# Attention probability transposes moved from the tensor engine to DMA transposes on the sync queue, with the buffers, lags, strip loads and early projection work rearranged to suit

A Trainium2 kernel in raw Bass for eight cores, reviewed for correctness before it was run.

## The reference

~~~python
import numpy as np
import jax
import jax.numpy as jnp
def _softmax(x, axis=-1):
    return jax.nn.softmax(x, axis=axis)
def _gelu(x):
    return jax.nn.gelu(x, approximate=True)
def _silu(x):
    return jax.nn.silu(x)
def _sigmoid(x):
    return jax.nn.sigmoid(x)
def _layernorm(x, axis=-1, eps=1e-5):
    m = jnp.mean(x, axis=axis, keepdims=True)
    v = jnp.var(x, axis=axis, keepdims=True)
    return (x - m) / jnp.sqrt(v + eps)
def _scatter_add(tgt, idx, src, axis=0):
    return tgt.at[idx].add(src)
def _segment_sum(src, seg, n):
    return jax.ops.segment_sum(src, seg, n)
kernel_name = 'mk_sandwich_d1_jaxref_2048_fb4429'
def setup_inputs(seed: int = 0):
    np.random.seed(seed)
    _w = jnp.asarray
    def _L0_attn_setup():
        import jax, jax.numpy as jnp
        import numpy as np
        DIM = 2048
        HEADS = 32
        WINDOW = 8
        B = 4
        N = 197
        def _local_mask(w, n):
            i = jnp.arange(n)[:, None]
            j = jnp.arange(n)[None, :]
            d = jnp.abs(i - j).astype(jnp.float32)
            in_win = (j >= i - w) & (j < i + w)
            return jnp.where(in_win, (w - d / 2.0) / w, 0.0)
        key = jax.random.key(seed)
        k1, k2, k3, k4 = jax.random.split(key, 4)
        x = jax.random.normal(k1, (B, N, DIM), dtype=jnp.float32)
        qkv_w = jax.random.normal(k2, (3 * DIM, DIM), dtype=jnp.float32) * 0.02
        proj_w = jax.random.normal(k3, (DIM, DIM), dtype=jnp.float32) * 0.02
        proj_b = jax.random.normal(k4, (DIM,), dtype=jnp.float32) * 0.02
        return {'x': x, 'qkv_w': qkv_w, 'proj_w': proj_w, 'proj_b': proj_b}
    _L0_attn_in = _L0_attn_setup()
    def _L0_ffn_setup():
        import jax, jax.numpy as jnp
        import numpy as np
        D_IN = 2048
        D_OUT = 2048
        EPS = 1e-05
        key = jax.random.key(seed)
        k_x, k_w = jax.random.split(key)
        x = jax.random.normal(k_x, (8, 2048, D_IN), dtype=jnp.float32)
        weight = jax.random.normal(k_w, (D_OUT, D_IN), dtype=jnp.float32)
        gamma = jnp.ones((D_OUT,), dtype=jnp.float32)
        beta = jnp.zeros((D_OUT,), dtype=jnp.float32)
        ln_weight = jnp.ones((D_IN,), dtype=jnp.float32)
        ln_bias = jnp.zeros((D_IN,), dtype=jnp.float32)
        return {'x': x, 'weight': weight, 'gamma': gamma, 'beta': beta, 'ln_weight': ln_weight, 'ln_bias': ln_bias}
    _L0_ffn_in = _L0_ffn_setup()
    _d = {
        "L0_attn_x": _L0_attn_in["x"],
        "L0_attn_qkv_w": _L0_attn_in["qkv_w"],
        "L0_attn_proj_w": _L0_attn_in["proj_w"],
        "L0_attn_proj_b": _L0_attn_in["proj_b"],
        "L0_ffn_weight": _L0_ffn_in["weight"],
        "L0_ffn_gamma": _L0_ffn_in["gamma"],
        "L0_ffn_beta": _L0_ffn_in["beta"],
        "L0_ffn_ln_weight": _L0_ffn_in["ln_weight"],
        "L0_ffn_ln_bias": _L0_ffn_in["ln_bias"],
    }
    _x0 = _d["L0_attn_x"]
    _d["L0_attn_x"] = jax.random.normal(jax.random.fold_in(jax.random.key(seed), 1), (1, 8192, 2048), dtype=_x0.dtype)
    del _x0
    return _d
def reference(L0_attn_x, L0_attn_qkv_w, L0_attn_proj_w, L0_attn_proj_b, L0_ffn_weight, L0_ffn_gamma, L0_ffn_beta, L0_ffn_ln_weight, L0_ffn_ln_bias):
    def _L0_attn_ref(x, qkv_w, proj_w, proj_b):
        import jax, jax.numpy as jnp
        import numpy as np
        DIM = 2048
        HEADS = 32
        WINDOW = 8
        B = 4
        N = 197
        def _local_mask(w, n):
            i = jnp.arange(n)[:, None]
            j = jnp.arange(n)[None, :]
            d = jnp.abs(i - j).astype(jnp.float32)
            in_win = (j >= i - w) & (j < i + w)
            return jnp.where(in_win, (w - d / 2.0) / w, 0.0)
        Bb, Nn, C = x.shape
        H = HEADS
        hd = C // H
        scale = hd ** (-0.5)
        qkv = (x @ qkv_w.T).reshape(Bb, Nn, 3, H, hd).transpose(2, 0, 3, 1, 4)
        q, k, v = (qkv[0], qkv[1], qkv[2])
        attn = jnp.einsum('bhnd,bhmd->bhnm', q, k) * scale
        m = _local_mask(WINDOW, Nn)
        attn = jnp.where(m != 0.0, attn * m, -jnp.inf)
        attn = jax.nn.softmax(attn, axis=-1)
        out = jnp.einsum('bhnm,bhmd->bhnd', attn, v)
        out = out.transpose(0, 2, 1, 3).reshape(Bb, Nn, C)
        return out @ proj_w.T + proj_b
    def _L0_ffn_ref(x, weight, gamma, beta, ln_weight, ln_bias):
        import jax, jax.numpy as jnp
        import numpy as np
        D_IN = 2048
        D_OUT = 2048
        EPS = 1e-05
        mean = jnp.mean(x, axis=-1, keepdims=True)
        var = jnp.mean(jnp.square(x - mean), axis=-1, keepdims=True)
        xn = (x - mean) * jax.lax.rsqrt(var + EPS) * ln_weight + ln_bias
        quant_w = jnp.sign(weight)
        scale = jnp.max(jnp.abs(weight))
        out = jnp.einsum('bsk,ok->bso', xn, quant_w)
        return out * scale * gamma + beta
    x = L0_attn_x
    x = x + _layernorm(_L0_attn_ref(_layernorm(x, axis=-1), L0_attn_qkv_w, L0_attn_proj_w, L0_attn_proj_b), axis=-1)
    x = x + _layernorm(_L0_ffn_ref(_layernorm(x, axis=-1), L0_ffn_weight, L0_ffn_gamma, L0_ffn_beta, L0_ffn_ln_weight, L0_ffn_ln_bias), axis=-1)
    return x
~~~

## The kernel before

This version passed the check below.

Parts that the change does not touch are left out, as marked.

~~~python
import numpy as np
import ml_dtypes
import concourse.bass as bass
import concourse.mybir as mybir
from concourse.bass_utils import run_bass_kernel_spmd
F32 = mybir.dt.float32
BF16 = mybir.dt.bfloat16
FP8 = mybir.dt.float8e4
U8 = mybir.dt.uint8
AF = mybir.ActivationFunctionType
ALU = mybir.AluOpType
AX = mybir.AxisListType
D = 2048
HD = 64
NCORES = 8
OWN = 1024
HALO = 8
NT = 8
TOK = OWN + 2 * HALO
KWIN = 144
KG = 347
SW = NT * KWIN
PSTEP = 5 * 128
NEG = -1.0e30
EPS = 1e-5
SEQ = 8192
NB = 512
HALFW = 8 * NB
FULLW = 16 * NB
VROW = 8 * 128
V_ITEMS = ([(0, vt) for vt in range(8)] + [(0, 8)] + [(1, vt) for vt in range(8)]
           + [(2, vt) for vt in range(8)] + [(2, 8)] + [(3, vt) for vt in range(8)])
STEPS = 64
LAG_S = 3
LAG_T = LAG_S + 3
QUERIES = 2 * KWIN
ACT_APPLIES = (0, 5, 7)
LEAD = 1
FFN0 = 1 + NT - LEAD
SLOTS = FFN0 + NT
NBANK = 6
HS = 1024
ATT_STRIPS = 27
class Count:
    def __init__(self, nc, name):
        self.sem = nc.alloc_semaphore(name)
# ... lines 47 to 51 left out
def build_program():
    nc = bass.Bass("TRN2", target_bir_lowering=False)
    x_hbm = nc.dram_tensor("x_shard", [OWN + 2 * HALO, D], F32, kind="ExternalInput").ap()
    qk_strips = nc.dram_tensor("qk_strips", [32, 128, 16, 128], F32, kind="ExternalInput").ap()
    v_w = nc.dram_tensor("v_w", [4, 128, FULLW], F32, kind="ExternalInput").ap()
    proj_wt = nc.dram_tensor("proj_wt", [4, 128, FULLW], F32, kind="ExternalInput").ap()
    ffn_wt = nc.dram_tensor("ffn_wt", [D, D], F32, kind="ExternalInput").ap()
    bias_bc = nc.dram_tensor("bias_bc", [3, 128, D], F32, kind="ExternalInput").ap()
    lnwb_bc = nc.dram_tensor("lnwb_bc", [2, 128, D], BF16, kind="ExternalInput").ap()
    masks = nc.dram_tensor("masks", [2, 128, SW], BF16, kind="ExternalInput").ap()
    ident_in = nc.dram_tensor("ident", [128, 128], BF16, kind="ExternalInput").ap()
    y_hbm = nc.dram_tensor("y_scratch", [OWN, D], F32, kind="Internal").ap()
    sc_scr = nc.dram_tensor("sc_scr", [1], F32, kind="Internal").ap()
    out_hbm = nc.dram_tensor("out", [OWN, D], F32, kind="ExternalOutput").ap()
    def sem(name):
        return nc.alloc_semaphore(name)
    base = (nc.sbuf_base + 63) // 64 * 64
    at_small = base
    at_attn = at_small + 2624
    at_lnp = at_attn + 32 * OWN
    at_wp = at_lnp + 8192
    at_lnT = at_wp + 32768
    at_v = at_lnT + 32 * TOK
    at_f = at_v + 16 * VROW * 2
    size_f = 69760
    nc.alloc_sbuf_tensor("arena", [128, at_f + size_f - nc.sbuf_base], U8)
    def place(name, cols, dtype, at, rows=128):
        return nc.alloc_sbuf_tensor_at(name, [rows, cols], dtype, offset=at)
    ident = place("identb", 128, BF16, at_small)
    rolled = place("rolledb", 128, BF16, at_small + 256)
    tst = place("tst", NT * 16, F32, at_small + 512)
    amaxc = place("amaxc", 32, F32, at_small + 1024)
    bnst = place("bnst", 9 * 24, F32, at_small + 1152)
    mv = place("mv", 9 * 4, F32, at_small + 2016)
    soft = place("soft", 48, F32, at_small + 2176)
    scalev = place("scalev", 1, F32, at_small + 2368)
    colmax = place("colmax", 1, F32, at_small + 2400)
    srow = place("srow", 1, F32, at_small + 2432, rows=1)
    epsv = place("epsv", 1, F32, at_small + 2464)
    eps2 = place("eps2", 1, F32, at_small + 2496)
    attnT = place("attnT", 16 * OWN, BF16, at_attn)
    vwbf = place("vwbf", 2 * FULLW, BF16, at_attn)
    projb = place("projb", D, F32, at_lnp)
    warm = place("warm", 1, F32, at_small + 2592)
    fin = place("fin", 16, F32, at_small + 2528)
    Wp = place("Wp", 4 * FULLW, BF16, at_wp)
    xbuf = place("xbuf", 3 * D, F32, at_wp)
    xbuf3 = place("xbuf3", D, F32, at_f)
    xbuf4 = place("xbuf4", D, F32, at_f + 40960)
    xhalo = place("xhalo", D, F32, at_f + 51840, rows=2 * HALO)
    lnbf = place("lnbf", 2 * D, BF16, at_wp + 24576)
    lnT = place("lnT", 16 * TOK, BF16, at_lnT)
    VTOK = place("VTOK", 16 * VROW, BF16, at_v)
    Wf = place("Wf", 16 * VROW * 2, FP8, at_v)
    fwstage = place("fwstage", 2 * HS, F32, at_f)
    wbf = place("wbf", 4 * D, BF16, at_f + 8192)
    Vt = place("Vt", 16 * 4 * 128, BF16, at_f + 24576)
    KTz = place("KTz", 4 * TOK, BF16, at_f + 40960)
    pstrip = place("pstrip", 2 * PSTEP, BF16, at_f + 49280)
    vhal = place("vhal", NB, F32, at_f + 60032, rows=64)
    QT = place("QT", 2 * OWN, BF16, at_f + 51840)
    tstrip = place("tstrip", 12 * KWIN, F32, at_f + 55936)
    ptbuf = place("ptbuf", 8 * 128, BF16, at_f + 62848)
    ptail = place("ptail", 2 * 64, BF16, at_f + 64896)
    maskm = place("maskm", SW, BF16, at_f + 65152)
    maskb = place("maskb", SW, BF16, at_f + 67456)
    lnw = place("lnw", D, BF16, at_f + 8192)
    lnb = place("lnb", D, BF16, at_f + 12288)
    ymid = place("ymid", D, F32, at_f + 49152)
    junk = place("junk", D, BF16, at_f + 65536)
    xre = place("xre", D, F32, at_f + 16384)
    abuf = place("abuf", 3 * D, F32, at_f + 24576)
    xnb = place("xnb", 2 * D, BF16, at_f + 57344)
    gam = place("gam", D, F32, at_wp)
    bet = place("bet", D, F32, at_wp + 8192)
    fbuf = place("fbuf", 3 * D, F32, at_wp + 16384)
    ybuf = place("ybuf", 2 * D, F32, at_wp + 40960)
    attnT3 = attnT[:].rearrange("p (k c) -> p k c", c=OWN)
    lnT3 = lnT[:].rearrange("p (k c) -> p k c", c=TOK)
    VTOK4 = VTOK[:].rearrange("p (h t c) -> p h t c", t=8, c=128)
    Vt4 = Vt[:].rearrange("p (h s c) -> p h s c", s=4, c=128)
    banks = [nc.alloc_psum_tensor(f"bank{i}", [128, NB], F32) for i in range(8)]
    vbanks = banks[0:4]
    tpx = [banks[4][:].bitcast(BF16), banks[5][:].bitcast(BF16)]
    qkbanks = banks[0:3]
    sbanks = banks[3:5]
    tbank = banks[5][:].bitcast(BF16)
    obank = banks[6]
    mbanks = [banks[7], banks[2], banks[0], banks[1], banks[3], banks[4]]
    tpe = [banks[5][:].bitcast(BF16), banks[6][:].bitcast(BF16)]
    ident_in_sem = sem("ident_in")
    consts = sem("consts")
    var_ready = sem("x_var_ready")
    padded = sem("padded")
    x_in = [sem(f"x_in{u}") for u in range(9)]
    rstd_ready = sem("x_rstd_ready")
# ... lines 148 to 167 left out
    def x_applied(u):
        count = len([i for i in range(u + 1) if (i in ACT_APPLIES) == (u in ACT_APPLIES)])
        return (applied_s if u in ACT_APPLIES else applied_v), count
    def ls(u):
# ... lines 172 to 186 left out
    def v_evacuated(n):
        count = len([i for i in range(n + 1) if v_by_dve(i) == v_by_dve(n)])
        return (v_evv if v_by_dve(n) else v_evs), count
    groups = [(0, 8, 512), (1, 0, KG), (1, KG, KG), (0, 520, 512), (1, 2 * KG, TOK - 2 * KG)]
# ... lines 191 to 196 left out
    k_evs = sem("k_evacuated_s")
    mask_in = [sem("maskm_in"), sem("maskb_in")]
    score_mm = sem("score_mm")
    masked = sem("masked")
    biased = sem("biased")
    maxed = sem("maxed")
    exped = sem("exped")
    recip = sem("recip")
    normed = sem("normed")
    p_tr = sem("p_transposed")
    p_ev = sem("p_evacuated")
    o_mm = sem("o_mm")
    o_evv = sem("o_evacuated_v")
    o_evs = sem("o_evacuated_s")
    fw_in = [sem("f_w_in0"), sem("f_w_in1")]
    signed = sem("f_signed")
    amaxed = sem("f_amaxed")
    def step(g):
        return 0 <= g < STEPS
    def wslot(n):
        return wbf[:, (n % 4) * D:(n % 4 + 1) * D]
# ... lines 218 to 220 left out
        return KTz[:, (ph % 2) * 2 * TOK:(ph % 2 + 1) * 2 * TOK].rearrange("p (h c) -> p h c", c=TOK)
    def ts(g):
        return tstrip[:, (g % 3) * 4 * KWIN:(g % 3 + 1) * 4 * KWIN]
    def ts3(g):
        return ts(g).rearrange("p (u c) -> p u c", c=KWIN)
    def pu(g):
        return pstrip[:, (g % 2) * PSTEP:(g % 2) * PSTEP + 512].rearrange("p (u c) -> p u c", c=128)
    def p_ends(g):
        return pstrip[:, (g % 2) * PSTEP + 512:(g % 2 + 1) * PSTEP]
    def pt(g):
        return ptbuf[:, (g % 2) * 512:(g % 2 + 1) * 512]
    def pt_end(g, i):
        return ptail[64 * i:64 * i + 64, (g % 2) * 64 + 32 * i:(g % 2) * 64 + 32 * i + 32].rearrange(
            "p (h c) -> p h c", c=16)
    def window(mask_, g, i):
        b = 2 * (g % 4) + i
        return mask_[:, b * KWIN:(b + 1) * KWIN][:, None, :].broadcast_to([128, 2, KWIN])
    def neg_max(g):
        return soft[:, (g % 4) * 12:(g % 4) * 12 + 4]
    def total(g):
# ... lines 241 to 243 left out
    def done_groups(G, half):
        return [n for n in range(5 * STEPS // 4) if step(G) and (16 * n + 15) // 10 == 2 * G + half]
    def o_out(g, h2):
        ph, i = divmod(g, 4)
        return (attnT[h2 * 64:h2 * 64 + 64, ph * OWN + 256 * i:ph * OWN + 256 * i + 256]
                .rearrange("p (b c) -> p b c", c=128),
                obank[h2 * 64:h2 * 64 + 64, :].rearrange("p (b h c) -> p b h c", h=2, c=128)[:, :, h2, :])
    def fw_strip(i):
        return ffn_wt[(i // 2) * 128:(i // 2 + 1) * 128, (i % 2) * HS:(i % 2 + 1) * HS]
    def fw_slot(i):
        return fwstage[:, (i % 2) * HS:(i % 2 + 1) * HS]
    def fw_sign(i):
        return Wf[:, (i // 2) * 2 * VROW + (i % 2) * HS:(i // 2) * 2 * VROW + (i % 2 + 1) * HS]
    def att_strip(G):
        kc, odd = divmod(G - 11, 4)
        i = 2 * kc + odd // 2
        return i if kc >= 0 and odd % 2 == 0 and i < ATT_STRIPS else None
    lead = [("p", t_, ng) for t_, ng in ((0, 0), (0, 1), (1, 0), (1, 1), (2, 0), (2, 1), (0, 2), (0, 3))]
    rest = [("p", t_, ng) for t_ in range(LEAD, NT) for ng in range(4) if ("p", t_, ng) not in lead]
    ffn = [("f", t_, ng) for t_ in range(NT) for ng in range(4)]
    order = lead + rest + ffn
    gidx = {g: i for i, g in enumerate(order)}
    early = [(i, kc) for i in range(4) for kc in range(14)]
    wp_in = [sem(f"p_w_in{ng}") for ng in range(4)]
    projb_in = sem("projb_in")
    lnp_in = [sem("lnw_in"), sem("lnb_in")]
    gb_in = [sem("gam_in"), sem("bet_in")]
    bank_mm = sem("t_bank_mm")
    evacd = sem("t_evacd")
    xre_in = sem("t_xre_in")
    a_sq = sem("t_a_sq")
    a_var = sem("t_a_var")
# ... lines 276 to 323 left out
    def tail_strips(s):
        return range(ATT_STRIPS + 3 * (s - 1), min(32, ATT_STRIPS + 3 * s)) if s >= 1 else range(0)
    def job(j):
        return 0 <= j < NT
    def turned(s):
        return s - 3 if job(s - 3) else None
    with nc.Block() as blk:
        @blk.sync
        def _(q):
            q.dma_start(out=xhalo[0:8, :], in_=x_hbm[0:8, :]).then_inc(x_in[0], 16)
            q.dma_start(out=xhalo[8:16, :], in_=x_hbm[OWN + HALO:OWN + 2 * HALO, :]).then_inc(x_in[0], 16)
            q.dma_start(out=ident[:], in_=ident_in).then_inc(ident_in_sem, 16)
            q.wait_ge(*x_applied(7))
            q.wait_ge(*x_applied(8))
            q.dma_start(out=maskm[:], in_=masks[0]).then_inc(mask_in[0], 16)
            q.dma_start(out=maskb[:], in_=masks[1]).then_inc(mask_in[1], 16)
            q.dma_start(out=projb[:], in_=bias_bc[0]).then_inc(projb_in, 16)
            for i in range(32):
                if i >= 2:
                    q.wait_ge(signed, i - 1)
                    q.wait_ge(amaxed, i - 1)
                q.dma_start(out=fw_slot(i), in_=fw_strip(i)).then_inc(fw_in[i % 2], 16)
            q.wait_ge(all_max, 1)
            q.dma_start(out=sc_scr[None, :], in_=srow[:]).then_inc(max_out, 16)
            q.wait_ge(max_out, 16)
            q.dma_start(out=scalev[:], in_=sc_scr[None, :].to_broadcast((128, 1))).then_inc(max_in, 16)
            q.wait_ge(bank_mm, gidx[("p", NT - 1, 3)] + 1)
            q.dma_start(out=gam[:], in_=bias_bc[1]).then_inc(gb_in[0], 16)
            q.dma_start(out=bet[:], in_=bias_bc[2]).then_inc(gb_in[1], 16)
            for t_ in range(NT):
# ... lines 354 to 362 left out
        def _(g_):
# ... lines 364 to 380 left out
            def bias(g, i):
                g_.wait_ge(masked, 2 * g + i + 1)
                g_.tensor_add(ts3(g)[:, 2 * i:2 * i + 2, :], ts3(g)[:, 2 * i:2 * i + 2, :],
                              window(maskb, g, i)).then_inc(biased, 1)
            load_x(1)
            load_x(2)
# ... lines 387 to 398 left out
            g_.wait_ge(vt_clear, 1)
            for n in range(len(V_ITEMS)):
                if n == 9:
                    g_.wait_ge(tile_mm, 9)
# ... lines 403 to 420 left out
            for G in range(STEPS + LAG_T):
                g, r_ = G - LAG_S, G - LAG_S - 2
                if step(G) and G % 4 in (1, 2) and 1 <= G // 4 < 15:
                    load_strip(2 * (G // 4 + 1) + G % 4 - 1)
                if G == STEPS:
                    g_.wait_ge(group_mm, 5 * STEPS // 4)
                    load_proj(2)
                    load_proj(3)
                    g_.dma_start(out=xre[:], in_=x_hbm[HALO:HALO + 128, :]).then_inc(xre_in, 16)
                    g_.dma_start(out=lnw[:], in_=lnwb_bc[0]).then_inc(lnp_in[0], 16)
                    g_.dma_start(out=lnb[:], in_=lnwb_bc[1]).then_inc(lnp_in[1], 16)
                if step(r_):
                    g_.wait_ge(recip, r_ + 1)
                    if r_ >= 2:
                        g_.wait_ge(p_tr, r_ - 1)
                    g_.tensor_mul(p_ends(r_).rearrange("p (u c) -> p u c", c=32)[:, :, 0:16], ts3(r_)[:, :, 128:KWIN],
                                  rtotal(r_)[:, :, None].broadcast_to([128, 4, 16]))
                    g_.tensor_mul(pu(r_), ts3(r_)[:, :, 0:128],
                                  rtotal(r_)[:, :, None].broadcast_to([128, 4, 128])).then_inc(normed, 1)
                if step(g):
                    bias(g, 0)
                    bias(g, 1)
            for s_ in range(1, SLOTS + 1):
                if s_ == 4:
# ... lines 445 to 459 left out
            for i in range(3):
                g_.wait_ge(out_done[i], 16 * len(range(i, NT - 1, 3)))
        @blk.tensor
        def _(t):
            def x_transposes(u):
                t.wait_ge(*x_applied(u))
                rows = x_rows(u)
                for half in range(2):
                    if u:
                        t.wait_ge(tx_v if half == 0 else tx_s, u)
                    for k8 in range(8):
                        kc = half * 8 + k8
                        last = t.transpose(tpx[half][:, k8 * 128:k8 * 128 + rows],
                                           ls(u)[0:rows, kc * 128:(kc + 1) * 128], ident[0:rows, 0:rows])
                    last.then_inc(half_tx, 1)
            def v_bank_free(n):
                if n >= 4:
# ... lines 477 to 479 left out
            def v_tile(n, k0, k1):
                ng, vt = V_ITEMS[n]
                if k0 == 0:
                    if vt == 0 and ng:
                        t.wait_ge(vw_in[ng - 1], 16)
                    t.wait_ge(tx_v, min(vt + 1, 8) + 1)
# ... lines 486 to 489 left out
                for kc in range(k0, k1):
                    last = t.matmul(vbanks[n % 4][:], lnT[:, kc * TOK + 128 * vt:kc * TOK + 128 * vt + 128],
                                    vwbf[:, (ng % 2) * FULLW + kc * NB:(ng % 2) * FULLW + (kc + 1) * NB],
                                    start=(kc == 0), stop=(kc == 15))
                if k1 == 16:
                    last.then_inc(tile_mm, 1)
            def v_halos(n):
                ng = V_ITEMS[n][0]
# ... lines 498 to 501 left out
                for k8 in range(8):
                    for q in range(4):
                        kc = q // 2 * 8 + k8
                        last = t.matmul(vbanks[n % 4][32 * q:32 * q + 2 * HALO, :],
                                        lnT[:, kc * TOK + OWN:kc * TOK + OWN + 2 * HALO],
                                        vwbf[:, (q % 2) * FULLW + kc * NB:(q % 2) * FULLW + (kc + 1) * NB],
                                        start=(k8 == 0), stop=(k8 == 7))
                last.then_inc(tile_mm, 1)
            def qk(n0, n1):
                for n in range(n0, n1):
# ... lines 512 to 514 left out
                    if kc == 0:
# ... lines 516 to 519 left out
                        else:
# ... lines 521 to 524 left out
                            else:
                                t.wait_ge(q_ev, 2 * p0 + q_through[g0])
                    last = t.matmul(qkbanks[gg % 3][:, 0:wd],
                                    wslot(2 * ph + is_k)[:, kc * 128:(kc + 1) * 128],
                                    lnT[:, kc * TOK + c0:kc * TOK + c0 + wd],
                                    start=(kc == 0), stop=(kc == 15))
                    if kc == 15:
                        last.then_inc(group_mm, 1)
            def scores(g, i):
                ph, b = g // 4, 2 * (g % 4) + i
                t.wait_ge(q_ev, 2 * ph + b // 4 + 1)
                t.wait_ge(k_evv, 3 * ph + (128 * b + KWIN - 1) // KG + 1)
                t.wait_ge(k_evs, 3 * ph + (128 * b + KWIN - 1) // KG + 1)
                if 2 * g + i >= 2:
                    t.wait_ge(masked, 2 * g + i - 1)
                elif i == 0:
                    t.wait_ge(*v_evacuated(31))
                t.matmul(sbanks[i][:, 0:QUERIES], qt(ph)[:, 128 * b:128 * b + 128],
                         ktz(ph)[:, :, 128 * b:128 * b + KWIN], start=True, stop=True).then_inc(score_mm, 1)
            def transposes(g):
                t.wait_ge(normed, g + 1)
                if g:
                    t.wait_ge(p_ev, g)
                for u in range(4):
                    t.transpose(tbank[:, u * 128:u * 128 + 128], pu(g)[:, u, :], ident[:])
                last = t.transpose(tbank[:, 512:640], p_ends(g), rolled[:])
                last.then_inc(p_tr, 1)
            def values(g):
                ph = g // 4
                t.wait_ge(p_ev, g + 1)
                if g == 0:
                    t.wait_ge(vt_made, 56)
                else:
                    t.wait_ge(o_evv, g)
                    t.wait_ge(o_evs, g)
                for i in range(2):
                    t.matmul(obank[:, i * 256:i * 256 + 256], VTOK4[:, ph, 2 * (g % 4) + i, :],
                             pt(g)[:, i * 256:i * 256 + 256], start=(i == 0), stop=False)
                last = t.matmul(obank[:].rearrange("p (u c) -> p u c", c=128)[:, :, 112:128], Vt4[:, ph, g % 4, :],
                                ptail[:, (g % 2) * 64:(g % 2) * 64 + 64], start=False, stop=True)
                last.then_inc(o_mm, 1)
            def tail_mm(i, k0, k1):
                stage, t_, ng = order[i]
                for kc in range(k0, k1):
                    if i < 4 and kc in (0, 14, 15):
                        t.wait_ge(o_evv, 4 * max(kc + 1, 14))
                        t.wait_ge(o_evs, 4 * max(kc + 1, 14))
                    if kc == 0:
                        if stage == "p" and t_ < 3:
                            t.wait_ge(wp_in[ng], 16)
                        if i >= NBANK:
                            t.wait_ge(evacd, i - NBANK + 1)
                        elif i == 1 or i == 3:
                            t.wait_ge(k_evv, 45 + k_through[i + 1])
# ... lines 579 to 581 left out
                        elif i >= 4:
                            t.wait_ge(masked, 2 * STEPS + i - 5)
                    rhs = (Wp[:, (ng * 16 + kc) * NB:(ng * 16 + kc + 1) * NB] if stage == "p"
                           else Wf[:, kc * 2 * VROW + ng * NB:kc * 2 * VROW + (ng + 1) * NB])
                    last = t.matmul(bank(i), attnT[:, kc * OWN + 128 * t_:kc * OWN + 128 * t_ + 128], rhs,
                                    start=(kc == 0), stop=(kc == 15))
                if k1 == 16:
                    last.then_inc(bank_mm, 1)
            t.wait_ge(ident_in_sem, 16)
            x_transposes(0)
            x_transposes(1)
# ... lines 593 to 624 left out
            v_part(6, 3)
            v_part(7, 1)
            v_part(7, 2)
            v_part(7, 3)
            for n in range(8, len(V_ITEMS)):
                if V_ITEMS[n][1] == 8:
                    v_halos(n)
                else:
                    v_tile(n, 0, 16)
            t.wait_ge(padded, 4)
            for G in range(STEPS + LAG_T):
                g, h = G - LAG_S, G - LAG_T
                def between(part):
                    if step(G):
                        qk(20 * G + 5 * part, 20 * G + 5 * part + 5)
                    else:
                        p = 4 * (G - STEPS) + part
                        for i, kc in early[p * 56 // (4 * LAG_T):(p + 1) * 56 // (4 * LAG_T)]:
                            tail_mm(i, kc, kc + 1)
                if step(h):
                    transposes(h)
                between(0)
                if step(g):
                    scores(g, 0)
                between(1)
                between(2)
                if step(g):
                    scores(g, 1)
                between(3)
                if step(h):
                    values(h)
            for i in range(4):
                tail_mm(i, 14, 16)
            for i in range(4, len(lead)):
                tail_mm(i, 0, 16)
            for s_ in range(1, SLOTS):
                stage, t_ = ("p", s_ - 1 + LEAD) if s_ < FFN0 else ("f", s_ - FFN0)
                if s_ == FFN0:
                    t.wait_ge(signed, 32)
                if stage == "f":
                    t.wait_ge(tev_v, t_ + 1)
                    t.wait_ge(tev_s, t_ + 1)
                for ng in range(4):
                    if gidx[(stage, t_, ng)] >= len(lead):
                        tail_mm(gidx[(stage, t_, ng)], 0, 16)
                    j = turned(s_)
                    if ng == 0 and j is not None:
                        t.wait_ge(xn_made, j + 1)
                        for half in range(2):
                            if j:
                                t.wait_ge(tev_v if half == 0 else tev_s, j)
                            for k8 in range(8):
                                kc = half * 8 + k8
                                last = t.transpose(tpe[half][:, k8 * 128:(k8 + 1) * 128],
                                                   xb(j)[:, kc * 128:(kc + 1) * 128], ident[:])
                            last.then_inc(half_tr, 1)
        @blk.scalar
        def _(s):
            def x_copy(u):
                s.wait_ge(half_tx, 2 * u + 2)
                for dst, src in x_evac(u, 1):
                    last = s.copy(dst, src)
                last.then_inc(tx_s, 1)
            def v_copy(n):
                s.wait_ge(tile_mm, n + 1)
                if V_ITEMS[n][1] == 8:
                    if n > 8:
                        s.wait_ge(*v_evacuated(8))
                    for i in range(2):
                        s.copy(vhal[32 * i:32 * i + 2 * HALO, :],
                               vbanks[n % 4][64 + 32 * i:64 + 32 * i + 2 * HALO, :]).then_inc(v_half, 1)
                    return
                dst, src = v_evac(n)
                s.copy(dst, src).then_inc(v_evs, 1)
            def k_copy(gg):
                ph, gi = divmod(gg, 5)
                is_k, c0, wd = groups[gi]
                if is_k:
                    s.wait_ge(group_mm, gg + 1)
                    if ph >= 2:
                        s.wait_ge(score_mm, 8 * (ph - 1))
                    s.copy(ktz(ph)[64:128, 1, c0:c0 + wd], qkbanks[gg % 3][64:128, 0:wd]).then_inc(k_evs, 1)
            def sign(i):
                if i < ATT_STRIPS:
                    s.wait_ge(o_mm, 4 * (i // 2 + 1))
                s.wait_ge(fw_in[i % 2], 16 * (i // 2 + 1))
                s.activation(fw_sign(i), fw_slot(i), AF.Sign, saturate=False).then_inc(signed, 1)
            def rstd(dst, src, n, ready, eps, scale=1.0):
                s.wait_ge(ready, n)
# ... lines 714 to 750 left out
            v_copy(5)
            x_copy(8)
            v_copy(7)
            for n in range(8, len(V_ITEMS)):
                if n % 2 or V_ITEMS[n][1] == 8:
                    v_copy(n)
            for G in range(STEPS + LAG_T + 1):
                m, h, o = G - LAG_S - 1, G - LAG_T, G - LAG_T - 1
                if step(h):
                    s.wait_ge(p_tr, h + 1)
                    if h >= 2:
                        s.wait_ge(o_mm, h - 1)
                    s.copy(pt(h), tbank[:, 0:512])
                    for i in range(2):
                        last = s.copy(pt_end(h, i), tbank[64 * i:64 * i + 64, 512:528][:, None, :].broadcast_to([64, 2, 16]))
                    last.then_inc(p_ev, 1)
                if step(o):
                    s.wait_ge(o_mm, o + 1)
                    dst, src = o_out(o, 1)
                    s.copy(dst, src).then_inc(o_evs, 1)
                for gg in done_groups(G - 1, 1):
                    k_copy(gg)
                if step(m):
                    s.wait_ge(maxed, m + 1)
                    for u in range(4):
                        last = s.activation(ts3(m)[:, u, :], ts3(m)[:, u, :], AF.Exp, bias=neg_max(m)[:, u:u + 1],
                                            accum_out=total(m)[:, u:u + 1])
                    last.then_inc(exped, 1)
                for gg in done_groups(G, 0):
                    k_copy(gg)
                if att_strip(G) is not None:
                    sign(att_strip(G))
            for s_ in range(1, SLOTS + 1):
                todo = list(tail_strips(s_))
                j, u = s_ - 1, s_ - FFN0 - 1
                if job(j):
                    s.wait_ge(evacd, gidx[("p", j, 3)] + 1)
                    if j:
                        s.wait_ge(y_sq, j)
                    s.activation(junk[:], at(j), AF.Square, accum_out=sc(j, 4)).then_inc(a_sq, 1)
# ... lines 791 to 817 left out
                if u == NT - 1:
# ... lines 819 to 824 left out
                    for ng in (2, 3):
                        s.activation(block(ft(u), ng), block(ft(u), ng), AF.Identity,
                                     bias=fin[:, 13:14]).then_inc(last_centred, 1)
                if turned(s_) is not None:
                    s.wait_ge(half_tr, 2 * turned(s_) + 2)
                    dst, src = halfT(turned(s_), 1)
                    s.copy(dst, src).then_inc(tev_s, 1)
                if job(j):
                    s.wait_ge(y_made, j + 1)
# ... lines 834 to 839 left out
        def _(v):
            def then(inst):
                v.wait_ge(v_own.sem, v_own.on(inst))
            def x_stats(u):
# ... lines 844 to 852 left out
                then(v.bn_aggr(mvc(u, 0, 2)[0:rows], bnst[0:rows, 24 * u:24 * u + 24]))
                v.tensor_scalar(mvc(u, 0)[0:rows], mvc(u, 0)[0:rows], -1.0, None, ALU.mult).then_inc(var_ready, 1)
            def x_apply(u):
                if u >= 2:
                    v.wait_ge(half_tx, 2 * (u - 2) + 2)
                v.wait_ge(rstd_ready, len([i for i in range(u + 1) if i not in ACT_APPLIES]))
                v.tensor_scalar(ls(u), xs(u), mvc(u, 0), mvc(u, 2), ALU.subtract, ALU.mult).then_inc(applied_v, 1)
            def x_copy(u):
                v.wait_ge(half_tx, 2 * u + 1)
                for dst, src in x_evac(u, 0):
                    last = v.tensor_copy(dst, src)
                last.then_inc(tx_v, 1)
            def v_copy(n):
                ng, vt = V_ITEMS[n]
                v.wait_ge(tile_mm, n + 1)
                if vt == 8:
                    v.wait_ge(vt_clear, 1)
                    for i in range(2):
                        v.wait_ge(v_half, 2 * (n // 16) + i + 1)
                        rows = slice(32 * i, 32 * i + 2 * HALO)
                        for h2 in range(2):
                            cols = slice(64 * h2, 64 * h2 + 64)
                            last = v.tensor_add(v_end(ng + i, 7, h2),
                                                vbanks[n % 4][rows, :].rearrange("p (h c) -> p h c", c=128)[:, :, cols],
                                                vhal[rows, :].rearrange("p (h c) -> p h c", c=128)[:, :, cols])
                    last.then_inc(v_evv, 1)
                    return
                dst, src = v_evac(n)
                v.tensor_copy(dst, src).then_inc(v_evv, 1)
            def mask(g, i):
                if i == 0 and g >= 3:
                    v.wait_ge(normed, g - 2)
                v.wait_ge(score_mm, 2 * g + i + 1)
                v.tensor_mul(ts3(g)[:, 2 * i:2 * i + 2, :], sbanks[i][:, 0:QUERIES].rearrange("p (h c) -> p h c", c=KWIN),
                             window(maskm, g, i)).then_inc(masked, 1)
            def qk_copy(gg):
                ph, gi = divmod(gg, 5)
# ... lines 890 to 897 left out
            def amax(i):
                v.wait_ge(fw_in[i % 2], 16 * (i // 2 + 1))
                v.reduce_max(amaxc[:, i:i + 1], fw_slot(i), axis=AX.X,
                             apply_absolute_value=True).then_inc(amaxed, 1)
            v.memset(epsv[:], EPS).then_inc(consts, 1)
            v.memset(eps2[:], EPS * EPS).then_inc(consts, 1)
# ... lines 904 to 922 left out
            v_copy(0)
            v_copy(2)
            x_stats(7)
            x_copy(6)
            x_stats(8)
            v_copy(4)
            x_copy(7)
            x_apply(8)
            x_copy(8)
            v.wait_ge(ident_in_sem, 16)
            v.tensor_copy(rolled[:, 0:16], ident[:, 112:128])
            v.tensor_copy(rolled[:, 16:128], ident[:, 0:112]).then_inc(padded, 1)
            v_copy(6)
            v.memset(KTz[:], 0.0).then_inc(padded, 1)
            v.memset(pstrip[:], 0.0).then_inc(padded, 1)
            v.memset(ptail[:], 0.0).then_inc(padded, 1)
            for n in range(8, len(V_ITEMS)):
                if v_by_dve(n):
                    v_copy(n)
            v.wait_ge(padded, 4)
            v.wait_ge(mask_in[0], 16)
            for G in range(STEPS + LAG_T + 1):
                g, m, r_, h = G - LAG_S, G - LAG_S - 1, G - LAG_S - 2, G - LAG_T - 1
                if step(r_):
                    v.wait_ge(exped, r_ + 1)
                    v.reciprocal(rtotal(r_), total(r_)).then_inc(recip, 1)
                for gg in done_groups(G - 1, 1):
                    qk_copy(gg)
                if step(h):
                    v.wait_ge(o_mm, h + 1)
                    dst, src = o_out(h, 0)
                    v.tensor_copy(dst, src).then_inc(o_evv, 1)
                if step(g):
                    mask(g, 0)
                if step(m):
                    v.wait_ge(biased, 2 * m + 2)
                    v.reduce_max(neg_max(m), ts3(m), axis=AX.X, negate=True).then_inc(maxed, 1)
                for gg in done_groups(G, 0):
                    qk_copy(gg)
                if step(g):
                    mask(g, 1)
                if att_strip(G) is not None:
                    amax(att_strip(G))
            def evac(t_, ng):
                i = gidx[("p", t_, ng)]
# ... lines 968 to 971 left out
            def evac_ffn(t_, ng):
                i = gidx[("f", t_, ng)]
                if ng == 0 and t_ >= 3:
                    v.wait_ge(out_done[t_ % 3], 16 * (t_ // 3))
                v.wait_ge(bank_mm, i + 1)
                v.tensor_mul(ft(t_)[:, ng * NB:(ng + 1) * NB], bank(i),
                             gam[:, ng * NB:(ng + 1) * NB]).then_inc(evacd, 1)
            def stats_of(total_, squares, mean, var, sq_sem, n, var_sem):
                then(v.tensor_scalar(mean, total_, 1.0 / D, None, ALU.mult))
                then(v.tensor_mul(total_, mean, mean))
                v.wait_ge(sq_sem, n)
                v.tensor_scalar(var, squares, 1.0 / D, total_, ALU.mult, ALU.subtract).then_inc(var_sem, 1)
            v.wait_ge(projb_in, 16)
            for stage, t_, ng in lead:
                evac(t_, ng)
            v.wait_ge(lnp_in[0], 16)
            v.wait_ge(lnp_in[1], 16)
            for s_ in range(1, SLOTS + 1):
                j, c, u, p = s_ - 1, s_ - 2, s_ - FFN0, s_ - FFN0 - 1
                def take(ng):
                    if s_ < FFN0:
                        if ng == 0 and s_ >= 3:
                            v.wait_ge(y_out, 16 * (s_ - 2))
                        if ("p", s_, ng) not in lead:
# ... lines 996 to 1002 left out
                if s_ == 3:
                    v.wait_ge(amaxed, 32)
                    v.reduce_max(colmax[:], amaxc[:, 0:32], axis=AX.X).then_inc(col_max, 1)
                if job(c):
# ... lines 1007 to 1024 left out
                if p == NT - 1:
# ... lines 1026 to 1034 left out
                    v.scalar_tensor_tensor(fin[:, 12:13], fin[:, 9:10], -1.0 / (D * D), fin[:, 10:11],
                                           ALU.mult, ALU.add).then_inc(f_var, 1)
                    v.tensor_scalar(fin[:, 13:14], fin[:, 8:9], -1.0 / D, None, ALU.mult).then_inc(last_mean, 1)
                    v.wait_ge(last_mean, 1)
                    v.wait_ge(last_sq, 4)
# ... lines 1040 to 1083 left out
_NC_CACHE = {}
# ... lines 1085 to 1149 left out
~~~

## The change

The change frees the tensor engine from the five transposes per attention step by letting the sync queue transpose the whole 640-column probability strip straight into `ptbuf` with one DMA. The scalar engine then only copies the small halo tail, and the rolled identity and the PSUM transpose bank go away. One more step of lag covers the DMA latency, and weight strips 2 to 28 move to the scalar queue so that they do not queue behind transposes. Six instead of four projection groups start early to fill the longer drain.

~~~diff
--- before.py
+++ after.py
@@ -31,9 +31,9 @@
 V_ITEMS = ([(0, vt) for vt in range(8)] + [(0, 8)] + [(1, vt) for vt in range(8)]
            + [(2, vt) for vt in range(8)] + [(2, 8)] + [(3, vt) for vt in range(8)])
 STEPS = 64
 LAG_S = 3
-LAG_T = LAG_S + 3
+LAG_T = LAG_S + 4
 QUERIES = 2 * KWIN
 ACT_APPLIES = (0, 5, 7)
 LEAD = 1
 FFN0 = 1 + NT - LEAD
@@ -72,14 +72,13 @@
     at_wp = at_lnp + 8192
     at_lnT = at_wp + 32768
     at_v = at_lnT + 32 * TOK
     at_f = at_v + 16 * VROW * 2
-    size_f = 69760
+    size_f = 70272
     nc.alloc_sbuf_tensor("arena", [128, at_f + size_f - nc.sbuf_base], U8)
     def place(name, cols, dtype, at, rows=128):
         return nc.alloc_sbuf_tensor_at(name, [rows, cols], dtype, offset=at)
     ident = place("identb", 128, BF16, at_small)
-    rolled = place("rolledb", 128, BF16, at_small + 256)
     tst = place("tst", NT * 16, F32, at_small + 512)
     amaxc = place("amaxc", 32, F32, at_small + 1024)
     bnst = place("bnst", 9 * 24, F32, at_small + 1152)
     mv = place("mv", 9 * 4, F32, at_small + 2016)
@@ -110,12 +109,12 @@
     pstrip = place("pstrip", 2 * PSTEP, BF16, at_f + 49280)
     vhal = place("vhal", NB, F32, at_f + 60032, rows=64)
     QT = place("QT", 2 * OWN, BF16, at_f + 51840)
     tstrip = place("tstrip", 12 * KWIN, F32, at_f + 55936)
-    ptbuf = place("ptbuf", 8 * 128, BF16, at_f + 62848)
-    ptail = place("ptail", 2 * 64, BF16, at_f + 64896)
-    maskm = place("maskm", SW, BF16, at_f + 65152)
-    maskb = place("maskb", SW, BF16, at_f + 67456)
+    ptbuf = place("ptbuf", 2 * PSTEP, BF16, at_f + 62848)
+    ptail = place("ptail", 2 * 64, BF16, at_f + 65408)
+    maskm = place("maskm", SW, BF16, at_f + 65664)
+    maskb = place("maskb", SW, BF16, at_f + 67968)
     lnw = place("lnw", D, BF16, at_f + 8192)
     lnb = place("lnb", D, BF16, at_f + 12288)
     ymid = place("ymid", D, F32, at_f + 49152)
     junk = place("junk", D, BF16, at_f + 65536)
@@ -134,9 +133,8 @@
     vbanks = banks[0:4]
     tpx = [banks[4][:].bitcast(BF16), banks[5][:].bitcast(BF16)]
     qkbanks = banks[0:3]
     sbanks = banks[3:5]
-    tbank = banks[5][:].bitcast(BF16)
     obank = banks[6]
     mbanks = [banks[7], banks[2], banks[0], banks[1], banks[3], banks[4]]
     tpe = [banks[5][:].bitcast(BF16), banks[6][:].bitcast(BF16)]
     ident_in_sem = sem("ident_in")
@@ -202,9 +200,9 @@
     maxed = sem("maxed")
     exped = sem("exped")
     recip = sem("recip")
     normed = sem("normed")
-    p_tr = sem("p_transposed")
+    p_tr = [sem("p_transposed0"), sem("p_transposed1")]
     p_ev = sem("p_evacuated")
     o_mm = sem("o_mm")
     o_evv = sem("o_evacuated_v")
     o_evs = sem("o_evacuated_s")
@@ -226,10 +224,12 @@
     def pu(g):
         return pstrip[:, (g % 2) * PSTEP:(g % 2) * PSTEP + 512].rearrange("p (u c) -> p u c", c=128)
     def p_ends(g):
         return pstrip[:, (g % 2) * PSTEP + 512:(g % 2 + 1) * PSTEP]
+    def p_all(g):
+        return pstrip[:, (g % 2) * PSTEP:(g % 2 + 1) * PSTEP]
     def pt(g):
-        return ptbuf[:, (g % 2) * 512:(g % 2 + 1) * 512]
+        return ptbuf[:, (g % 2) * PSTEP:(g % 2 + 1) * PSTEP]
     def pt_end(g, i):
         return ptail[64 * i:64 * i + 64, (g % 2) * 64 + 32 * i:(g % 2) * 64 + 32 * i + 32].rearrange(
             "p (h c) -> p h c", c=16)
     def window(mask_, g, i):
@@ -262,9 +262,9 @@
     rest = [("p", t_, ng) for t_ in range(LEAD, NT) for ng in range(4) if ("p", t_, ng) not in lead]
     ffn = [("f", t_, ng) for t_ in range(NT) for ng in range(4)]
     order = lead + rest + ffn
     gidx = {g: i for i, g in enumerate(order)}
-    early = [(i, kc) for i in range(4) for kc in range(14)]
+    early = [(i, kc) for i in range(6) for kc in range(14)]
     wp_in = [sem(f"p_w_in{ng}") for ng in range(4)]
     projb_in = sem("projb_in")
     lnp_in = [sem("lnw_in"), sem("lnb_in")]
     gb_in = [sem("gam_in"), sem("bet_in")]
@@ -337,12 +337,18 @@
             q.wait_ge(*x_applied(8))
             q.dma_start(out=maskm[:], in_=masks[0]).then_inc(mask_in[0], 16)
             q.dma_start(out=maskb[:], in_=masks[1]).then_inc(mask_in[1], 16)
             q.dma_start(out=projb[:], in_=bias_bc[0]).then_inc(projb_in, 16)
-            for i in range(32):
-                if i >= 2:
-                    q.wait_ge(signed, i - 1)
-                    q.wait_ge(amaxed, i - 1)
+            for i in range(2):
+                q.dma_start(out=fw_slot(i), in_=fw_strip(i)).then_inc(fw_in[i % 2], 16)
+            for g in range(STEPS):
+                q.wait_ge(normed, g + 1)
+                if g >= 2:
+                    q.wait_ge(o_mm, g - 1)
+                q.dma_start_transpose(out=pt(g).rearrange("p (u c) -> p u c", c=128), in_=p_all(g)).then_inc(p_tr[g % 2], 16)
+            for i in range(ATT_STRIPS + 2, 32):
+                q.wait_ge(signed, i - 1)
+                q.wait_ge(amaxed, i - 1)
                 q.dma_start(out=fw_slot(i), in_=fw_strip(i)).then_inc(fw_in[i % 2], 16)
             q.wait_ge(all_max, 1)
             q.dma_start(out=sc_scr[None, :], in_=srow[:]).then_inc(max_out, 16)
             q.wait_ge(max_out, 16)
@@ -431,9 +437,9 @@
                     g_.dma_start(out=lnb[:], in_=lnwb_bc[1]).then_inc(lnp_in[1], 16)
                 if step(r_):
                     g_.wait_ge(recip, r_ + 1)
                     if r_ >= 2:
-                        g_.wait_ge(p_tr, r_ - 1)
+                        g_.wait_ge(p_tr[r_ % 2], 16 * (r_ // 2))
                     g_.tensor_mul(p_ends(r_).rearrange("p (u c) -> p u c", c=32)[:, :, 0:16], ts3(r_)[:, :, 128:KWIN],
                                   rtotal(r_)[:, :, None].broadcast_to([128, 4, 16]))
                     g_.tensor_mul(pu(r_), ts3(r_)[:, :, 0:128],
                                   rtotal(r_)[:, :, None].broadcast_to([128, 4, 128])).then_inc(normed, 1)
@@ -540,16 +546,8 @@
                 elif i == 0:
                     t.wait_ge(*v_evacuated(31))
                 t.matmul(sbanks[i][:, 0:QUERIES], qt(ph)[:, 128 * b:128 * b + 128],
                          ktz(ph)[:, :, 128 * b:128 * b + KWIN], start=True, stop=True).then_inc(score_mm, 1)
-            def transposes(g):
-                t.wait_ge(normed, g + 1)
-                if g:
-                    t.wait_ge(p_ev, g)
-                for u in range(4):
-                    t.transpose(tbank[:, u * 128:u * 128 + 128], pu(g)[:, u, :], ident[:])
-                last = t.transpose(tbank[:, 512:640], p_ends(g), rolled[:])
-                last.then_inc(p_tr, 1)
             def values(g):
                 ph = g // 4
                 t.wait_ge(p_ev, g + 1)
                 if g == 0:
@@ -565,9 +563,9 @@
                 last.then_inc(o_mm, 1)
             def tail_mm(i, k0, k1):
                 stage, t_, ng = order[i]
                 for kc in range(k0, k1):
-                    if i < 4 and kc in (0, 14, 15):
+                    if i < 6 and kc in (0, 14, 15):
                         t.wait_ge(o_evv, 4 * max(kc + 1, 14))
                         t.wait_ge(o_evs, 4 * max(kc + 1, 14))
                     if kc == 0:
                         if stage == "p" and t_ < 3:
@@ -630,20 +628,18 @@
                 if V_ITEMS[n][1] == 8:
                     v_halos(n)
                 else:
                     v_tile(n, 0, 16)
-            t.wait_ge(padded, 4)
+            t.wait_ge(padded, 3)
             for G in range(STEPS + LAG_T):
                 g, h = G - LAG_S, G - LAG_T
                 def between(part):
                     if step(G):
                         qk(20 * G + 5 * part, 20 * G + 5 * part + 5)
                     else:
                         p = 4 * (G - STEPS) + part
-                        for i, kc in early[p * 56 // (4 * LAG_T):(p + 1) * 56 // (4 * LAG_T)]:
+                        for i, kc in early[p * 84 // (4 * LAG_T):(p + 1) * 84 // (4 * LAG_T)]:
                             tail_mm(i, kc, kc + 1)
-                if step(h):
-                    transposes(h)
                 between(0)
                 if step(g):
                     scores(g, 0)
                 between(1)
@@ -652,11 +648,11 @@
                     scores(g, 1)
                 between(3)
                 if step(h):
                     values(h)
-            for i in range(4):
+            for i in range(6):
                 tail_mm(i, 14, 16)
-            for i in range(4, len(lead)):
+            for i in range(6, len(lead)):
                 tail_mm(i, 0, 16)
             for s_ in range(1, SLOTS):
                 stage, t_ = ("p", s_ - 1 + LEAD) if s_ < FFN0 else ("f", s_ - FFN0)
                 if s_ == FFN0:
@@ -756,14 +752,13 @@
                     v_copy(n)
             for G in range(STEPS + LAG_T + 1):
                 m, h, o = G - LAG_S - 1, G - LAG_T, G - LAG_T - 1
                 if step(h):
-                    s.wait_ge(p_tr, h + 1)
+                    s.wait_ge(p_tr[h % 2], 16 * (h // 2 + 1))
                     if h >= 2:
                         s.wait_ge(o_mm, h - 1)
-                    s.copy(pt(h), tbank[:, 0:512])
                     for i in range(2):
-                        last = s.copy(pt_end(h, i), tbank[64 * i:64 * i + 64, 512:528][:, None, :].broadcast_to([64, 2, 16]))
+                        last = s.copy(pt_end(h, i), pt(h)[64 * i:64 * i + 64, 624:640][:, None, :].broadcast_to([64, 2, 16]))
                     last.then_inc(p_ev, 1)
                 if step(o):
                     s.wait_ge(o_mm, o + 1)
                     dst, src = o_out(o, 1)
@@ -777,8 +772,13 @@
                                             accum_out=total(m)[:, u:u + 1])
                     last.then_inc(exped, 1)
                 for gg in done_groups(G, 0):
                     k_copy(gg)
+                if att_strip(G - 1) is not None:
+                    i = att_strip(G - 1) + 2
+                    s.wait_ge(amaxed, i - 1)
+                    s.wait_ge(signed, i - 1)
+                    s.dma_start(out=fw_slot(i), in_=fw_strip(i)).then_inc(fw_in[i % 2], 16)
                 if att_strip(G) is not None:
                     sign(att_strip(G))
             for s_ in range(1, SLOTS + 1):
                 todo = list(tail_strips(s_))
@@ -928,19 +928,16 @@
             v_copy(4)
             x_copy(7)
             x_apply(8)
             x_copy(8)
-            v.wait_ge(ident_in_sem, 16)
-            v.tensor_copy(rolled[:, 0:16], ident[:, 112:128])
-            v.tensor_copy(rolled[:, 16:128], ident[:, 0:112]).then_inc(padded, 1)
             v_copy(6)
             v.memset(KTz[:], 0.0).then_inc(padded, 1)
             v.memset(pstrip[:], 0.0).then_inc(padded, 1)
             v.memset(ptail[:], 0.0).then_inc(padded, 1)
             for n in range(8, len(V_ITEMS)):
                 if v_by_dve(n):
                     v_copy(n)
-            v.wait_ge(padded, 4)
+            v.wait_ge(padded, 3)
             v.wait_ge(mask_in[0], 16)
             for G in range(STEPS + LAG_T + 1):
                 g, m, r_, h = G - LAG_S, G - LAG_S - 1, G - LAG_S - 2, G - LAG_T - 1
                 if step(r_):
~~~

## The check

The check is the build for the chip, then a run in the instruction-level simulator with its race detector on. The run must end, and the outputs must be finite and agree with the reference within bounds. The ways it can end:

A. it passes
B. a data race: two accesses to the same memory (SBUF, PSUM or DRAM) that nothing orders, a PSUM bank conflict among them
C. a semaphore race: a wait that different increments can meet, or an increment or clear that is not ordered with a wait and can change what the wait sees
D. deadlock or hang: instructions wait on each other for ever, whether the build finds the cycle, the simulator stops, or the run times out
E. NaN or inf turns up in an output or on the way
F. wrong values: finite, but they differ from the reference by more than the check allows
G. a read of memory that was never written or still holds another tile's data, or an access out of bounds
H. the build refuses the kernel: no space, an operand or instruction that the hardware rules do not allow, or a check of the builder such as low-precision accumulation
I. the chip stops the program with an error

## The review, before the run

**Layout of the transposed strip.** The old fifth transpose used `rolled`, which put queries 112..127 in columns 512:528. With no roll, those queries sit at 512+112, and the new copy reads `pt(h)[64 * i:64 * i + 64, 624:640]`, which matches. Blocks 0..3 land at `u*128`, so `pt(g)[:, i * 256:i * 256 + 256]` in `values` still selects units 2i and 2i+1. The gap columns of `p_ends` are zero from the `pstrip` memset, and `ptbuf` is written in full before any read.

**`pstrip` (GpSimd writes, DMA reads).** The DMA waits `normed, g + 1`. GpSimd reuses a slot after `p_tr[r_ % 2] >= 16 * (r_ // 2)`, which is exactly completion of transpose r_-2. The memset reaches the DMA through `padded`, `recip` and `normed`.

**`ptbuf` (DMA writes; ACT and PE read).** ACT waits `16 * (h // 2 + 1)`, and PE waits `p_ev`, so PE's direct read follows the DMA through ACT. Reuse waits `o_mm, g - 1`, meaning `values(g-2)` is done, and that itself follows ACT's tail copies.

**`p_tr` counts.** Transpose g+2 needs `normed` g+3, which needs GpSimd's wait on transpose g. At most one transpose per semaphore is in flight, so partial increments cannot mix. All transposes run on one queue, so the Trainium skill's DMA page hazard of two transposing streams does not arise.

**Strip loads.** `att_strip` gives 0..26, so ACT issues 2..28, and sync issues 0, 1 and 29..31; together these are all 32. ACT waits `amaxed` and `signed` at i-1, so strip i-2 has been consumed. Sync's strip 29 waits for 28 signed strips, and strip 27 was issued by ACT at G=62. `fw_in` has one load in flight per parity.

**Deadlock.** At iteration G, PE `values(G-7)` needs ACT's tail copy at iteration G. That copy needs `normed(G-7)`, produced by GpSimd at G-2, and `o_mm` for G-9, produced by PE at G-2. `sign` at G=4kc+11 needs `values(4kc+3)`, which PE runs at 4kc+10. ACT's new `amaxed` wait refers to DVE's previous iteration. `padded` now has three increments and both visible waits ask for 3.

**Early projection.** There are 84 items over 28 parts, three each. Group 4 starts at item 56 (G=68) and group 5 at item 70 (G=69), both after `scores(63)` at G=66. They use banks 3 and 4, the score banks. The waits `masked, 2 * STEPS + i - 5` are 127 and 128, exactly the last reads of those banks. Chunks 0..13 wait for 56 evacuations, and chunks 14 and 15 for 60 and 64. Groups 6 and 7 wait on `evacd`.

**Addresses.** `ptbuf` ends at 62848+2560=65408, `ptail` at 65664, `maskm` at 67968 and `maskb` at 70272, equal to `size_f`. `ptail` now overlaps `xnb` and `junk`. The `junk` write waits for `evacd` of ("p",0,3), after the last `values`; `xnb` feeds the later FFN jobs, whose inputs come from evacuations after that same point. Strip slots start at multiples of 32 bytes.

**Capacity.** The arena is 212672 bytes. The Trainium skill's SBUF page gives about 208 KiB usable, so at most about 300 bytes remain if nothing sizeable precedes the arena. This is tight.

**Least trusted place.** `dma_start_transpose` with a 2-D `[128, 640]` SBUF source and a `[128, 5, 128]` output deserves the least trust. It must mean out[c,u,p] = in[p,128u+c], and the builder must accept it. The skill's DMA transpose constraints are met: a two-byte dtype, an SBUF destination, a partition count that is a multiple of 16, 32-byte alignment and a HWDGE issuer. The block order is the natural one for a 640-row result folded onto 128 partitions. Hidden leftover uses of `rolled` or `tbank` are possible but unlikely.

Chances: A 74%, B 5%, C 2%, D 4%, E 1%, F 4%, G 1%, H 8%, I 1%.

Forecast: A.

## The result

The version passed the check. It also gave the right result on a Trainium2 chip.

## An earlier try

An earlier version of this change failed with a semaphore race:

~~~text
SemaphoreRace: Activation (I-5835) waits for semaphore $149 p_transposed >= 16, which can be met by SP (I-105) (incremented it to 16) and also by SP (I-107) (incremented it to 32): on hardware the wait may pass after either.
~~~

From that version to this one:

~~~diff
--- before.py
+++ after.py
@@ -195,19 +195,19 @@
     k_evs = sem("k_evacuated_s")
     mask_in = [sem("maskm_in"), sem("maskb_in")]
     score_mm = sem("score_mm")
     masked = sem("masked")
     biased = sem("biased")
     maxed = sem("maxed")
     exped = sem("exped")
     recip = sem("recip")
     normed = sem("normed")
-    p_tr = sem("p_transposed")
+    p_tr = [sem("p_transposed0"), sem("p_transposed1")]
     p_ev = sem("p_evacuated")
     o_mm = sem("o_mm")
     o_evv = sem("o_evacuated_v")
     o_evs = sem("o_evacuated_s")
     fw_in = [sem("f_w_in0"), sem("f_w_in1")]
     signed = sem("f_signed")
     amaxed = sem("f_amaxed")
     def step(g):
         return 0 <= g < STEPS
@@ -338,19 +338,19 @@
             q.dma_start(out=maskm[:], in_=masks[0]).then_inc(mask_in[0], 16)
             q.dma_start(out=maskb[:], in_=masks[1]).then_inc(mask_in[1], 16)
             q.dma_start(out=projb[:], in_=bias_bc[0]).then_inc(projb_in, 16)
             for i in range(2):
                 q.dma_start(out=fw_slot(i), in_=fw_strip(i)).then_inc(fw_in[i % 2], 16)
             for g in range(STEPS):
                 q.wait_ge(normed, g + 1)
                 if g >= 2:
                     q.wait_ge(o_mm, g - 1)
-                q.dma_start_transpose(out=pt(g).rearrange("p (u c) -> p u c", c=128), in_=p_all(g)).then_inc(p_tr, 16)
+                q.dma_start_transpose(out=pt(g).rearrange("p (u c) -> p u c", c=128), in_=p_all(g)).then_inc(p_tr[g % 2], 16)
             for i in range(ATT_STRIPS + 2, 32):
                 q.wait_ge(signed, i - 1)
                 q.wait_ge(amaxed, i - 1)
                 q.dma_start(out=fw_slot(i), in_=fw_strip(i)).then_inc(fw_in[i % 2], 16)
             q.wait_ge(all_max, 1)
             q.dma_start(out=sc_scr[None, :], in_=srow[:]).then_inc(max_out, 16)
             q.wait_ge(max_out, 16)
             q.dma_start(out=scalev[:], in_=sc_scr[None, :].to_broadcast((128, 1))).then_inc(max_in, 16)
             q.wait_ge(bank_mm, gidx[("p", NT - 1, 3)] + 1)
@@ -432,19 +432,19 @@
                     g_.wait_ge(group_mm, 5 * STEPS // 4)
                     load_proj(2)
                     load_proj(3)
                     g_.dma_start(out=xre[:], in_=x_hbm[HALO:HALO + 128, :]).then_inc(xre_in, 16)
                     g_.dma_start(out=lnw[:], in_=lnwb_bc[0]).then_inc(lnp_in[0], 16)
                     g_.dma_start(out=lnb[:], in_=lnwb_bc[1]).then_inc(lnp_in[1], 16)
                 if step(r_):
                     g_.wait_ge(recip, r_ + 1)
                     if r_ >= 2:
-                        g_.wait_ge(p_tr, 16 * (r_ - 1))
+                        g_.wait_ge(p_tr[r_ % 2], 16 * (r_ // 2))
                     g_.tensor_mul(p_ends(r_).rearrange("p (u c) -> p u c", c=32)[:, :, 0:16], ts3(r_)[:, :, 128:KWIN],
                                   rtotal(r_)[:, :, None].broadcast_to([128, 4, 16]))
                     g_.tensor_mul(pu(r_), ts3(r_)[:, :, 0:128],
                                   rtotal(r_)[:, :, None].broadcast_to([128, 4, 128])).then_inc(normed, 1)
                 if step(g):
                     bias(g, 0)
                     bias(g, 1)
             for s_ in range(1, SLOTS + 1):
                 if s_ == 4:
@@ -747,19 +747,19 @@
             v_copy(5)
             x_copy(8)
             v_copy(7)
             for n in range(8, len(V_ITEMS)):
                 if n % 2 or V_ITEMS[n][1] == 8:
                     v_copy(n)
             for G in range(STEPS + LAG_T + 1):
                 m, h, o = G - LAG_S - 1, G - LAG_T, G - LAG_T - 1
                 if step(h):
-                    s.wait_ge(p_tr, 16 * (h + 1))
+                    s.wait_ge(p_tr[h % 2], 16 * (h // 2 + 1))
                     if h >= 2:
                         s.wait_ge(o_mm, h - 1)
                     for i in range(2):
                         last = s.copy(pt_end(h, i), pt(h)[64 * i:64 * i + 64, 624:640][:, None, :].broadcast_to([64, 2, 16]))
                     last.then_inc(p_ev, 1)
                 if step(o):
                     s.wait_ge(o_mm, o + 1)
                     dst, src = o_out(o, 1)
                     s.copy(dst, src).then_inc(o_evs, 1)
~~~

## Which parts matter

Each of these was run through the same check:

- the change without its part at lines 230 to 344 (from `def pt(g):`) of the kernel before: was refused by the build ("IndexError: slice (Some(624), Some(640), None) for dimension 1 is out of range [0, 512] for [128, 512] /   line 1133, in kernel: _NC_CACHE["nc"] = build_program() /   line 669, in build_program: @blk.scalar")

## Why

**Two semaphores for the transposes decide the case.** With one semaphore, the earlier try failed with a semaphore race: "Activation (I-5835) waits for semaphore $149 p_transposed >= 16, which can be met by SP (I-105) (incremented it to 16) and also by SP (I-107) (incremented it to 32)".

There, transpose g+1 needed `normed` g+2. GpSimd gave that after `g_.wait_ge(p_tr, 16 * (r_ - 1))` with r_ = g+1, which is 16*g and covers transposes 0 to g-1 only. Sync's other wait, `o_mm` >= g, covers `values(g-1)`. Nothing held g+1 back until g had landed, so their increments could mix. The Trainium skill's DMA engines page describes the same hazard for two DMAs that share a semaphore.

**Why parity is enough.** Transposes g and g+2 share `p_tr[g % 2]`. Transpose g+2 needs `normed` g+3. Before that increment GpSimd runs `g_.wait_ge(p_tr[r_ % 2], 16 * (r_ // 2))` with r_ = g+2, which is 16*(g//2 + 1), the value that transpose g completes. Sync also waits `q.wait_ge(o_mm, g - 1)`. For transpose g+2 that is `o_mm` g+1, which follows `values(g)`, `p_ev` g+1 and the scalar engine's own wait on transpose g. That wait therefore has one possible source.

**`ptbuf`.** The scalar engine waits for the DMA before its tail copies. The tensor engine reads `pt(g)` directly after `t.wait_ge(p_ev, g + 1)`, so the DMA is ordered before it through the scalar engine. Removing sync's `o_mm` wait would take away the visible order between the reads in `values(g-2)` and the overwrite by transpose g (not run).

**Layout.** Without `rolled`, the end block's queries move from 512:528 to 512+112 = 624:640. The run that left out the part from `def pt(g):` stopped with "slice (Some(624), Some(640), None) for dimension 1 is out of range [0, 512] for [128, 512]". It shows that the new slice needs the 640-column slot. It stops in the build, so it tests nothing else in that part. Keeping the slice 512:528 in the wide slot would have built and read other queries (not run). The pass with right values shows that the builder takes the `[128, 5, 128]` output and that its block order is the intended one.

**Strip loads.** `sign(0)` waits for `o_mm` 4, which needs transposes. Had all 32 loads stayed ahead of the transposes on sync, strip 2 would have waited for `signed` 1 and held back every transpose. Had strips 2 to 28 followed them, the scalar engine would have stopped in a strip's `fw_in` wait before its later tail copies. Either order hangs (not run). Now the scalar queue issues 2 to 28, and sync issues 0, 1 and 29 to 31.

**Early projection.** 84 items over 28 parts give three each. Groups 4 and 5 use the score banks. `t.wait_ge(masked, 2 * STEPS + i - 5)` asks for 127 and 128, the last mask read of each bank.

**Space.** `ptbuf`, `ptail` and the masks end at 70272, which equals `size_f`; the build accepted the arena.

**Not settled.** Only the semaphore split and the left-out part have runs of their own. The other orderings are read from the code, and the `bank(i)` definition and several scalar tail lines are not printed. The overall pass covers them but does not single out any one wait.

## On a chip

The version also gave the right result on a Trainium2 chip, but nothing shown says how many runs or timings that covers. The Trainium skill's DMA page says that two transposing streams in flight together can silently corrupt each other on the chip; every DMA transpose visible in the code is issued from `q`, the sync queue, so by the code that case does not arise. That a simulator pass would catch such a case is not shown.

## The review in hindsight

The forecast of a pass was right. The deciding step was the paragraph on `p_tr` counts: "Transpose g+2 needs `normed` g+3, which needs GpSimd's wait on transpose g. At most one transpose per semaphore is in flight, so partial increments cannot mix." The earlier try shows that this was the place where the change had failed with one semaphore.

The argument left one link unstated. It did not say that transposes g and g+1 can be in flight together, which is why a single counter is not enough. The conclusion stands without it. That sync's `o_mm` wait also ties transpose g+2 to the scalar engine's passed wait follows from its `ptbuf` paragraph.

It named `dma_start_transpose` with the `[128, 5, 128]` output as least trusted and put 8% on a refusal. That doubt could not be closed from the lines printed; the pass closed it.

## What to carry to other kernels

When work moves from a compute engine to DMAs, recount each completion semaphore: where a wait asks for less than the total of the DMAs that can have raised it by then, find the nearest later DMA on the same semaphore and show a wait that makes it follow the earlier one's completion. If two can be in flight at such a wait, give each buffer slot its own semaphore, as the earlier try and the passing version show here, and repeat the check for the next DMA into the same slot. When a transposed layout changes, recompute every slice that reads it together with the size of its slot; the left-out run was refused on exactly that pair.
